# A change to a kernel

A Trainium2 kernel in raw Bass. Each change is traced through the code before it is run; then its result is given, and at the end why.

## The inputs

From the reference program:

~~~python
kernel_name = 'mk_conv_attn_hybrid_d4_conv_nchw256_r4_712b72'
~~~

The reference program's inputs, by name, type and shape:

~~~text
x: float32 [32, 64, 16, 16]
L0_conv_W: float32 [64, 4]
L0_conv_b: float32 [64]
L1_conv_Wq: float32 [64, 64]
L1_conv_bq: float32 [64]
L1_conv_Wkv: float32 [128, 64]
L1_conv_bkv: float32 [128]
L1_conv_Wproj: float32 [64, 64]
L1_conv_bproj: float32 [64]
L1_conv_dwc_w: float32 [8, 1, 5, 5]
L1_conv_dwc_b: float32 [8]
L1_conv_scale_param: float32 [1, 1, 64]
L2_attn_fc_w: float32 [64, 64]
L2_attn_fc_b: float32 [64]
L2_attn_score_w: float32 [64]
L2_ffn_gate_w: float32 [64, 16]
L2_ffn_gate_b: float32 [16]
L2_ffn_w1: float32 [16, 64, 128]
L2_ffn_w2: float32 [16, 64, 128]
L2_ffn_w3: float32 [16, 128, 64]
L3_attn_qkv_w: float32 [64, 1024]
L3_attn_qkv_b: float32 [1024]
L3_attn_lunchbox: float32 [64, 32]
L3_attn_proj_w: float32 [512, 64]
L3_attn_proj_b: float32 [64]
L3_ffn_gate_w: float32 [64, 16]
L3_ffn_gate_b: float32 [16]
L3_ffn_w1: float32 [16, 64, 128]
L3_ffn_w2: float32 [16, 64, 128]
L3_ffn_w3: float32 [16, 128, 64]
~~~

## The kernel

This version passes the check below. Parts that the changes do not touch are left out, as marked.

~~~python
# ... lines 1 to 4 stand in the diff
F32 = mybir.dt.float32
F32R = mybir.dt.float32r
ALU = mybir.AluOpType
ACT = mybir.ActivationFunctionType
AX = mybir.AxisListType
B, C, HH, WW = 32, 64, 16, 16
N = HH * WW
P = 128
Q = B // 2
NT = Q * 2 * 2
NH, HD = 8, C // 8
KS = 5
E, HID = 16, 128
H3 = 8
G = 4
# ... lines 20 to 24 left out
    def then(ins):
        n[0] += 1
        ins.then_inc(sem, 1)
        eng.wait_ge(sem, n[0])
    return then
def bcast(ap, shape):
    return ap.to_broadcast(shape)
def stage_norm(nc, sem, A, K, Xc, xn, wqkv, brow, rows2, wproj, rowk, epsv):
    with ExitStack() as st:
        def sb(name, shape, dt=F32):
            return st.enter_context(nc.sbuf_tensor(name, shape, dt))
        ps = st.enter_context(nc.psum_tensor("n_ps", [P, 8, BANK], F32))
# ... lines 37 to 61 left out
        with nc.Block() as block:
            @block.sync
            def _(sp):
# ... lines 65 to 78 left out
            def _(pool):
# ... lines 80 to 90 left out
            def _(act):
# ... lines 92 to 96 left out
                act.dma_start(K["ident"][:], A["k_ident"]).then_inc(big_w, 16)
                for half in range(2):
                    act.dma_start(w1[0:C, half, :], A["L1_conv_Wq"]).then_inc(big_w, 16)
                    act.dma_start(w1[C:P, half, :], A["L1_conv_Wkv"][0:C, :]).then_inc(big_w, 16)
                    act.dma_start(w2[0:C, half, :], A["L1_conv_Wkv"][C:2 * C, :]).then_inc(big_w, 16)
                    act.dma_start(w2[C:P, half, :], A["L1_conv_Wproj"]).then_inc(big_w, 16)
# ... lines 103 to 115 left out
            def _(pe):
# ... lines 117 to 122 left out
                pe.transpose(ps[:, 1, P:2 * P], w2[:].rearrange("p a c -> p (a c)"), K["ident"][:]).then_inc(wt_ready, 1)
# ... lines 124 to 130 left out
            def _(dve):
# ... lines 132 to 169 left out
                for b2 in range(2):
                    rows = slice(b2 * C, b2 * C + C)
# ... lines 172 to 190 left out
def stage_qkv(nc, sem, A, K, xn, wqkv, brow, rows2, rowk, epsv, QKf, V, FM, S):
    with ExitStack() as st:
        def sb(name, shape, dt=F32):
            return st.enter_context(nc.sbuf_tensor(name, shape, dt))
        ps = st.enter_context(nc.psum_tensor("q_ps", [P, 8, BANK], F32))
# ... lines 196 to 210 left out
        def rows(ap):
            return ap.rearrange("p (r c) -> p r c", c=C)
        with nc.Block() as block:
            @block.sync
            def _(sp):
# ... lines 216 to 219 left out
            def _(pe):
# ... lines 221 to 253 left out
            def _(act):
                def square(g):
                    if g >= 2:
                        act.wait_ge(cubed, g - 1)
                        act.wait_ge(norms, 2 * (g - 2) + 1)
                    act.activation(S[:, g % 2], part(QK, g), ACT.Square).then_inc(squared, 1)
# ... lines 260 to 264 left out
                def root(g):
                    act.wait_ge(norms, 2 * g + 2)
                    r = slice(g * QG * 8, (g + 1) * QG * 8)
                    act.activation(n2[:, r], n2[:, r], ACT.Sqrt).then_inc(roots, 1)
                    act.activation(n6[:, r], n6[:, r], ACT.Sqrt).then_inc(roots, 1)
# ... lines 270 to 318 left out
            def _(pool):
# ... lines 320 to 326 left out
            def _(dve):
# ... lines 328 to 350 left out
def stage_attend(nc, sem, A, K, Xc, QKf, V, FM, wproj, X, WR, XD, zeros, zeroed, weights_in):
    with ExitStack() as st:
        def sb(name, shape, dt=F32):
            return st.enter_context(nc.sbuf_tensor(name, shape, dt))
        ps = st.enter_context(nc.psum_tensor("a_ps", [P, 8, BANK], F32))
# ... lines 356 to 369 left out
        with nc.Block() as block:
            @block.sync
            def _(sp):
# ... lines 373 to 378 left out
                for part in range(PARTS):
                    rows = XD[part][0:NSB].rearrange("(p a) c -> p a c", p=P)
                    sp.dma_start(rows, zeros[:, 0:SB * C].unsqueeze(1).to_broadcast(rows.shape)).then_inc(zeroed, 16)
            @block.tensor
            def _(pe):
# ... lines 384 to 437 left out
            def _(act):
# ... lines 439 to 448 left out
            def _(pool):
# ... lines 450 to 456 left out
            def _(dve):
# ... lines 458 to 484 left out
class LayerNorm:
    def __init__(self, nc, sem, st, tag, X, out, done, room=None, sq=None):
        self.X, self.out, self.done = X, out, done
        self.xm = st.enter_context(nc.sbuf_tensor(tag + "xm", [P, Q, 2, 2 * C], F32))[:] if room is None else room
# ... lines 489 to 494 left out
    def flat(self, t, g):
        g %= t.shape[1] // QG
        return t[:, g * QG:(g + 1) * QG].rearrange("p q a c -> p (q a c)")
    def rows(self, t, g):
        return self.flat(t, g).rearrange("p (r c) -> p r c", c=C)
# ... lines 500 to 507 left out
    def center(self, dve, g):
        dve.wait_ge(self.mean_done, g + 1)
        dve.tensor_tensor(self.rows(self.xm, g), self.rows(self.X, g),
                          self.cols(self.mean, g).unsqueeze(2).to_broadcast([P, NT // G, C]),
                          ALU.add).then_inc(self.centered, 1)
    def square(self, act, g):
        act.wait_ge(self.centered, g + 1)
        if g >= 2:
            act.wait_ge(self.var_done, g - 1)
        act.activation(self.sq[:, g % 2], self.flat(self.xm, g), ACT.Square).then_inc(self.squared, 1)
    def root(self, act, g):
        act.wait_ge(self.var_done, g + 1)
        act.activation(self.cols(self.var, g), self.cols(self.var, g), ACT.Sqrt).then_inc(self.sd_done, 1)
    def scalar(self, act):
        for g in range(G + 1):
            if g < G:
                self.square(act, g)
            if g >= 1:
                self.root(act, g - 1)
    def sum(self, dve, then, g):
# ... lines 528 to 530 left out
    def variance(self, dve, then, g):
# ... lines 532 to 535 left out
    def normalize(self, dve, then, g):
# ... lines 537 to 541 left out
    def part_scalar(self, act, part):
        for g in (2 * part, 2 * part + 1):
            self.square(act, g)
        for g in (2 * part, 2 * part + 1):
            self.root(act, g)
    def part_vector(self, dve, then, part, more=lambda g: None):
        groups = (2 * part, 2 * part + 1)
        for step in (self.sum, lambda dve, then, g: self.center(dve, g), self.variance, self.normalize):
            for g in groups:
                step(dve, then, g)
        for g in groups:
            more(g)
    def vector(self, dve, then):
        for g in range(G + 3):
            if g < G:
                self.sum(dve, then, g)
            if 0 <= g - 2 < G:
                self.variance(dve, then, g - 2)
            if 0 <= g - 3 < G:
                self.normalize(dve, then, g - 3)
# ... lines 562 to 567 left out
def plain_norm_out(ln_of, xn):
    def out(g):
        ln, k = ln_of(), NT // G
        return [(ln.rows(ln.xm if xn is None else xn, g), ln.rows(ln.xm, g), ln.r[:, g * k:(g + 1) * k].unsqueeze(2).to_broadcast([P, k, C]))]
    return out
def stage_pool(nc, sem, A, K, X, LW):
    with ExitStack() as st:
        def sb(name, shape, dt=F32):
            return st.enter_context(nc.sbuf_tensor(name, shape, dt))
        ps = st.enter_context(nc.psum_tensor("p_ps", [P, 8, BANK], F32))
        H = sb("p_h", [P, Q, 2, 2 * C])
# ... lines 579 to 596 left out
        exp_in, exp_out, a_ready, spread, scanned = (sem("p_" + n) for n in ("xi", "xo", "ar", "sp", "sc"))
        weighed = [sem(f"p_wg{par}") for par in range(2)]
        ln = LayerNorm(nc, sem, st, "p_", X, plain_norm_out(lambda: ln, H), normed)
        def by_batch(t, par):
            return t[:, :, par, :].rearrange("p q (b c) -> p c q b", b=2)
        with nc.Block() as block:
# ... lines 603 to 611 left out
            def _(sp):
# ... lines 613 to 622 left out
            def _(pool):
# ... lines 624 to 631 left out
            def _(pe):
                pe.wait_ge(loaded, 96)
                pe.transpose(ps[:, 7, 0:C], wf[:].rearrange("p a c -> p (a c)"), K["ident"][0:C, 0:C]).then_inc(w_mm, 1)
# ... lines 635 to 654 left out
            def _(act):
                ln.scalar(act)
                for k in range(Q // 2):
                    act.wait_ge(ht_mm, k + 1)
                    act.copy(HT[:, 4 * k:4 * k + 4].rearrange("p a n -> p (a n)"), ps[:, k % 2, :]).then_inc(ht_ev, 1)
                for k in range(Q // 2):
                    act.wait_ge(fc_mm, k + 1)
                    act.activation(QT[:, 4 * k:4 * k + 4].rearrange("p a n -> p (a n)"), ps[:, 2 + k % 2, :],
                                   ACT.Tanh, bias=fb[:]).then_inc(tanh_done, 1)
# ... lines 664 to 666 left out
                for par in range(2):
                    act.copy(AE[:, par].rearrange("p (c b) -> p c b", b=B),
                             co[:, par, 0:1, :].to_broadcast([P, C, B])).then_inc(spread, 1)
            @block.vector
            def _(dve):
                then = counter(dve, own_v)
                ln.vector(dve, then)
                dve.wait_ge(w_mm, 1)
                dve.wait_ge(zeroed, 2)
                for b2 in range(2):
                    rows = slice(b2 * C, b2 * C + C)
                    dve.tensor_copy(wbd[rows, b2, :], ps[rows, 7, 0:C]).then_inc(w_ev, 1)
# ... lines 679 to 699 left out
                for par in range(2):
                    dve.wait_ge(spread, par + 1)
# ... lines 702 to 705 left out
SB = 4
SBT = (2 * P + E * (SB - 1)) // SB
TS = SBT * SB
PARTS = 2
TH = NT // PARTS
UNIT = 2
BSB = P // UNIT
BS = BSB * SB
NU = -(-((TH * SBT + E * (BSB - 1)) // BSB) // UNIT)
# ... lines 715 to 723 stand in the diff
            return kept.enter_context(nc.sbuf_tensor(L + name, shape, dt))
        self.nc, self.A, self.K, self.X, self.L, self.WR, self.XD, self.YD = nc, A, K, X, L, WR, XD, YD
        self.mx = sb("mx", [P, PARTS, 6, TH])
        self.slot = sb("slot", [P, PARTS, 2, TH], I32)
        self.place = sb("place", [P, PARTS, TH], I32)
        self.owner = sb("owner", [P, PARTS, NBLK], I32)
        self.gw, self.gb = sb("gw", [P, E]), sb("gb", [P, E])
# ... lines 731 to 735 left out
        self.tr_mm, self.tr_ev, self.lg_mm, self.lg_out, self.exp_in, self.exp_out = sems("tm", "te", "lm", "lv", "xi", "xo")
        self.counted, self.ranked, self.owned, self.chosen, self.placed, self.slotted = sems(
            "cn", "rk", "ow", "ch", "pl", "sl")
        self.apart, self.hot_out, self.sorted, self.xs_out = sems("ap", "ho", "so", "xv")
        self.scattered = sems(*(f"sc{j}" for j in range(NX)))
        self.gathered = sems(*(f"ga{j}" for j in range(PARTS * 4)))
        self.ln = LayerNorm(nc, sem, kept, L, X, plain_norm_out(lambda: self.ln, None), self.normed, room=0, sq=0)
    def tiles_room(self, st, tag, parts):
        self.ln.xm = st.enter_context(self.nc.sbuf_tensor(self.L + tag + "xm", [P, len(parts) * Q // PARTS, 2, 2 * C], F32))[:]
        self.xs = st.enter_context(self.nc.sbuf_tensor(self.L + tag + "xs", [SBT, NX, SB * C], F32))
        for part in parts:
            tiles = self.ln.xm.rearrange("p q a (b c) -> p (q a b) c", b=2)
            self.XN[part] = tiles[:, part % len(parts) * TH:(part % len(parts) + 1) * TH]
    def routing_room(self, st, tag, ps, sq=None):
        def sb(name, shape, dt=F32):
            return st.enter_context(self.nc.sbuf_tensor(self.L + tag + name, shape, dt))
        self.ps = ps
        self.ln.sq = sb("sq", [P, 2, QG * 4 * C])[:] if sq is None else sq
        self.XT = sb("xt", [P, 4, 4 * P])
        full = [P, TH, E]
        self.lg, self.key, self.one1 = sb("lg", full), sb("key", full), sb("one1", full)
        self.tot = sb("tot", full, F32R)
        self.pn, self.lcs, self.gb_, self.off, self.goff = (sb(n, full) for n in ("pn", "lcs", "gbase", "off", "goff"))
        self.pe, self.cum, self.nbk = (sb(n, [P, E, TH]) for n in ("pe", "cum", "nbk"))
        self.first, self.delta, self.turn = sb("first", [P, TH, E + 1]), sb("delta", [P, TH, E + 2]), sb("turn", [P, TH, E + 1])
# ... lines 761 to 769 stand in the diff
        def sems(*names):
            return [sem(self.L + n) for n in names]
        self.GY = [(outlives or st).enter_context(self.nc.sbuf_tensor(f"{self.L}gy{h}", [P, 2, TH, C], F32))
                   for h in range(PARTS - 1)] + self.GY[-1:]
        self.xb = sb("xb", [P, 4, SB * C])
        self.xc = sb("xc", [P, 2, 2, P])
        self.wr = sb("wr", [P, 3, UNIT, 2 * HID])
        self.gate = sb("gate", [P, 2, 2, BS])
        self.hid = sb("hid", [P, 2, UNIT, 2, P])
        self.yb = sb("yb", [P, 4, SB * C])
# ... lines 780 to 782 left out
        self.turned, self.xc_out, self.up, self.silu, self.prod, self.down, self.y_out = sems(
            "bt", "bx", "bu", "si", "pr", "bd", "yo")
    def load_gate(self, sp):
        for k in range(2):
            sp.dma_start(self.gw[k * C:(k + 1) * C, :], self.A[self.L + "_gate_w"]).then_inc(self.g_loaded, 16)
        sp.dma_start(self.gb[:], self.A[self.L + "_gate_b"].rearrange("(a c) -> a c", a=1).to_broadcast([P, E])
                     ).then_inc(self.g_loaded, 16)
    def landed(self, eng, part):
        for j in range(NX):
            eng.wait_ge(self.scattered[j], 16 * (part + 1) * (TH // NX))
    def sync(self, sp):
        def load(n):
            part = n // NU
            if n % NU == 0:
# ... lines 797 to 799 left out
            rows = self.XD[part][0:NSB].rearrange("(n p) c -> n p c", p=P)
            sp.dma_start(self.xb[:, n % 4], rows[n % NU]).then_inc(self.x_in[n % 4], 16)
        def store(n):
            sp.wait_ge(self.y_out, n + 1)
            rows = self.YD[n // NU].rearrange("(n p s) c -> n p (s c)", p=P, s=SB)
            sp.dma_start(rows[n % NU], self.yb[:, n % 4]).then_inc(self.stored[n % 4], 16)
        for n in range(PARTS * NU + 4):
            if n < PARTS * NU:
# ... lines 808 to 810 left out
        for j in range(4):
            sp.wait_ge(self.stored[j], 16 * ((PARTS * NU + 3 - j) // 4))
    def scatter(self, pool, part):
        pool.wait_ge(self.placed, part + 1)
        for i in range(TH):
            t = part * TH + i
            pool.wait_ge(self.xs_out, t // 2 + 1)
            pool.indirect_dma_start(self.XD[part], bass.IndirectOffsetOnAxis(self.place[0:SBT, part, i:i + 1], 0),
                                    self.xs[:, t % NX], None).then_inc(self.scattered[t % NX], 16)
    def gather(self, pool, part):
        if part < PARTS - 1:
            pool.wait_ge(self.slotted, part + 1)
            for j in range(4):
                pool.wait_ge(self.stored[j], 16 * (((part + 1) * NU + 3 - j) // 4))
        for t in range(TH):
            for k in range(2):
# ... lines 827 to 867 stand in the diff
        owners = self.owner[0:1, n // NU, n % NU * UNIT + b0:n % NU * UNIT + b1]
        _, found = self.nc.values_load_multi_w_load_instructions(owners, engines=[engine], min_val=0, max_val=E - 1)
        return found
    def stage(self, eng, engine, copy, n, b0, b1, done):
        found = self.experts(eng, engine, n, b0, b1)
        if n >= 3:
            eng.wait_ge(self.up, n - 2)
        for b in range(b0, b1):
            ins = copy(self.wr[:, n % 3, b], self.WR[:, bass.ds(found[b - b0], 1), 0:2 * HID].rearrange("p a w -> p (a w)"))
        ins.then_inc(done, 1)
# ... lines 878 to 888 stand in the diff
            pe.wait_ge(self.w_act, n + 1)
            pe.wait_ge(self.w_dve, n + 1)
            if n >= 2:
                pe.wait_ge(self.prod, n - 1)
            for b in range(UNIT):
                for w in range(2):
                    for half in range(2):
                        rows = slice(half * C, (half + 1) * C)
                        ins = pe.matmul(ps[:, 2 + n % 2 * 2 + half, w * BS + b * P:w * BS + (b + 1) * P],
                                        self.wr[rows, n % 3, b, w * HID:(w + 1) * HID],
# ... lines 899 to 911 stand in the diff
        found = {}
        for n in range(-2, last):
            if n + 2 < last:
                found[n + 2] = self.experts(pe, mybir.EngineType.PE, n + 2, 0, UNIT)
                turn(n + 2)
            if 0 <= n + 1 < last:
# ... lines 918 to 957 stand in the diff
                act.wait_ge(self.prod, n - 1)
            bank = 2 + n % 2 * 2
            act.activation(self.gate[:, n % 2], ps[:, bank:bank + 2, 0:BS], ACT.Silu).then_inc(self.silu, 1)
        last = PARTS * NU
        for n in range(-2, last):
            if n + 2 < last:
                tokens(n + 2)
# ... lines 965 to 1072 stand in the diff
            dve.wait_ge(self.silu, n + 1)
            if n >= 2:
                dve.wait_ge(self.down, n - 1)
            bank = 2 + n % 2 * 2
            parts = "p h (b c) -> p h b c"
            dve.tensor_tensor(self.hid[:, n % 2].rearrange("p b h c -> p h b c"), self.gate[:, n % 2].rearrange(parts, c=P),
                              ps[:, bank:bank + 2, BS:2 * BS].rearrange(parts, c=P), ALU.mult).then_inc(self.prod, 1)
        def result(n):
# ... lines 1081 to 1087 stand in the diff
        for n in range(2):
            weights(n)
        product(0)
        for n in range(last):
            if n + 2 < last:
                weights(n + 2)
# ... lines 1094 to 1099 stand in the diff
    def combine_quarter(self, dve, then, part, j):
        TQ = TH // 4
        dve.wait_ge(self.gathered[part * 4 + j], 16 * 2 * TQ)
        t0 = part * TH + j * TQ
        x = self.X[:].rearrange("p q a (b c) -> p (q a b) c", b=2)[:, t0:t0 + TQ]
        for k in range(2):
            y = self.GY[part][:, k, j * TQ:(j + 1) * TQ]
            share = self.mx[:, part, 4 + k, j * TQ:(j + 1) * TQ].unsqueeze(2).to_broadcast([P, TQ, C])
            then(dve.tensor_tensor(y, y, share, ALU.mult))
            then(dve.tensor_tensor(x, x, y, ALU.add))
def stage_mixture(nc, sem, mix, first, ready, weights_in, outlives=None):
    with ExitStack() as st:
        ps = st.enter_context(nc.psum_tensor(mix.L + "ps", [P, 8, BANK], F32))
# ... lines 1113 to 1119 stand in the diff
                if not first:
                    mix.load_gate(sp)
                mix.sync(sp)
            @block.gpsimd
            def _(pool):
                pool.wait_ge(*ready)
                for part in range(first, PARTS):
                    mix.scatter(pool, part)
                for part in range(PARTS - 1):
# ... lines 1129 to 1151 stand in the diff
def load_linear(sp, A, LW, loaded, zeroed):
    for k in range(2):
        rows = slice(k * C, (k + 1) * C)
        sp.dma_start(LW["wraw"][rows].rearrange("p a c -> p (a c)"), A["L3_attn_qkv_w"]).then_inc(loaded, 16)
        bias = A["L3_attn_qkv_b"].rearrange("(s h d) -> s d h", s=2, d=C)
        sp.dma_start(LW["bq"][rows], bias[0], allow_slow_non_contiguous=True).then_inc(loaded, 16)
        sp.dma_start(LW["bv"][rows], bias[1], allow_slow_non_contiguous=True).then_inc(loaded, 16)
        sp.dma_start(LW["lb"][rows], A["L3_attn_lunchbox"]).then_inc(loaded, 16)
# ... lines 1160 to 1163 left out
def stage_linear(nc, sem, A, K, X, WR, weights_in, LW, mix, mix_next):
# ... lines 1165 to 1169 left out
    with ExitStack() as st:
        def sb(name, shape, dt=F32):
            return st.enter_context(nc.sbuf_tensor("l_" + name, shape, dt))
        ps = st.enter_context(nc.psum_tensor("l_ps", [P, 8, BANK], F32))
# ... lines 1174 to 1188 left out
        def out(g):
            k = NT // G
            pairs = []
            for par in range(2):
                src = ln.xm[:, g % 2 * QG:(g % 2 + 1) * QG, par, :].rearrange("p q (b c) -> p q b c", b=2)
                dst = xn[:, g % 2 * 2 * QG:(g % 2 + 1) * 2 * QG, par, :].rearrange("p (q b) c -> p q b c", b=2)
                r = ln.r[:, g * k:(g + 1) * k].rearrange("p (q a b) -> p q a b", a=2, b=2)[:, :, par, :]
                pairs.append((dst, src, r.unsqueeze(3).to_broadcast([P, QG, 2, C])))
            return pairs
        ln = LayerNorm(nc, sem, st, "l_", X, out, normed,
                       room=xT[:].rearrange("p b n -> p (b n)").rearrange("p (q a c) -> p q a c", a=2, c=2 * C))
        mix_next.tiles_room(st, "l", range(1))
        with ExitStack() as room:
            mix_next.routing_room(room, "l", ps[:], sq=ln.sq)
        vh = sb("vh", [P, 2, H3, BC * P], F32R)
        vl = sb("vl", [P, 2, H3, BC * P], F32R)
        with nc.Block() as block:
            @block.sync
            def _(sp):
# ... lines 1208 to 1210 left out
            def _(pool):
# ... lines 1212 to 1214 left out
            def _(pe):
# ... lines 1216 to 1239 left out
                def project(k, step):
                    half, jj = step // 4, step % 4
                    if jj == 0:
                        if k >= 2:
                            pe.wait_ge(o_ev, 4 * (k - 1))
                        pe.wait_ge(vl_done, k * H3 + (half + 1) * H3 // 2)
# ... lines 1246 to 1265 left out
                def next_tokens():
                    pe.wait_ge(mix_next.tr_ev, TH // 8)
# ... lines 1268 to 1285 left out
            def _(act):
                def high(k, h):
# ... lines 1288 to 1291 left out
                    act.copy(vh[:, k % 2, h], vg[:, n % 4]).then_inc(vh_done, 1)
                def out_rows(k, half):
                    act.wait_ge(o_mm, 2 * k + half + 1)
# ... lines 1295 to 1297 left out
                    for par in range(2):
                        act.activation(oT[:, k % 2, :, par, 4 * half:4 * half + 4, :].rearrange("p b h m -> p h b m"),
                                       src[:, par], ACT.Identity, bias=pbias[:]).then_inc(o_ev, 1)
                def tokens(part):
                    ln.part_scalar(act, part)
                    for k in range(part * KP, (part + 1) * KP):
                        act.wait_ge(xt_mm, k + 1)
                        act.copy(xT[:, 4 * (k % KP):4 * (k % KP) + 4].rearrange("p b n -> p (b n)"), ps[:, k % 2, :]).then_inc(xt_ev, 1)
# ... lines 1306 to 1317 left out
            def _(dve):
                then = counter(dve, own_v)
                def prepare():
                    then(dve.memset(wv[:], 0.0))
                    for k in range(2):
                        rows = slice(k * C, (k + 1) * C)
                        dve.tensor_copy(wv[rows, :, k, :], wraw[rows, H3:2 * H3, :]).then_inc(w_ready, 1)
                    dve.tensor_copy(wq[:], wraw[:, 0:H3, :].unsqueeze(2).to_broadcast([P, H3, 2, C])).then_inc(w_ready, 1)
                    then(dve.tensor_copy(pw[:, :, 0, :], praw[:]))
                    dve.tensor_tensor(pw[:, :, 1, :], praw[:], pw[:, :, 0, :].bitcast(F32), ALU.subtract).then_inc(w_ready, 1)
                    then(dve.tensor_reduce(ls[:], lb[:], AX.X, ALU.add))
                    then(dve.tensor_scalar(ls[:], ls[:], SCALE, None, ALU.mult))
                    then(dve.tensor_scalar(bq[:], bq[:], float(N), None, ALU.mult))
# ... lines 1331 to 1383 left out
def stage_out(nc, sem, K, X, out, mix):
    with ExitStack() as st:
        ps = st.enter_context(nc.psum_tensor("o_ps", [P, 4, BANK], F32))
# ... lines 1387 to 1389 left out
        with nc.Block() as block:
            @block.gpsimd
            def _(pool):
                mix.gather(pool, PARTS - 1)
            @block.tensor
            def _(pe):
# ... lines 1396 to 1407 left out
            def _(act):
# ... lines 1409 to 1411 left out
            def _(dve):
# ... lines 1413 to 1416 left out
            def _(sp):
# ... lines 1418 to 1421 left out
def build(nc, A, out):
    with ExitStack() as ctx:
        def sb(name, shape, dt=F32):
            return ctx.enter_context(nc.sbuf_tensor(name, shape, dt))
# ... lines 1426 to 1433 left out
        X = sb("X", [P, Q, 2, 2 * C])
        K = {"ident": sb("ident", [P, P]), "iota": sb("iota", [P, NBLK]), "iotap": sb("iotap", [P, 1]),
             "fill": sb("fill", [P, TH]), "reset": sb("reset", [P, E * TH]), "fresh": sb("fresh", [P, TH * E]),
             "slots": sb("slots", [P, TS]), "dump": sb("dump", [P, TH]),
             "upper": sb("upper", [P, P], F32R), "ones": sb("ones", [P, P], F32R)}
        XD = [nc.dram_tensor(f"blocks_x{h}", (NSB + TH * SBT, SB * C), F32, kind="Internal").ap() for h in range(PARTS)]
        YD = [nc.dram_tensor(f"blocks_y{h}", (NBLK * BS, C), F32, kind="Internal").ap() for h in range(PARTS)]
        zeroed, weights_in = nc.alloc_semaphore(name="zeroed"), nc.alloc_semaphore(name="weights_in")
        with ExitStack() as st:
            def tmp(name, shape, dt=F32):
                return st.enter_context(nc.sbuf_tensor(name, shape, dt))
# ... lines 1445 to 1477 left out
def shape_constants():
# ... lines 1479 to 1496 left out
    slots = SB * np.arange(SBT)[None, :] + np.arange(SB)[:, None]
# ... lines 1498 to 1514 left out
def kernel(**inputs):
# ... lines 1516 to 1519 left out
    for name, a in [(n, inputs[n]) for n in _INS] + list(shape_constants().items()):
        a = np.ascontiguousarray(a)
        arrays[f"in_{name}"] = a
        A[name] = nc.dram_tensor(f"in_{name}", a.shape, mybir.dt.from_np(a.dtype), kind="ExternalInput").ap()
# ... lines 1524 to 1527 left out
~~~

## The check

Each version is built for the chip and then run in the instruction-level simulator with its race detector on. The run must end, and the outputs must be finite and agree with the reference within bounds. A version can fail by a data race, a semaphore race, a deadlock, NaN or inf, wrong values, a read of memory that it has not written, or a refusal by the build. The simulator fills memory that was never written with NaN and refuses most reads of bytes that still belong to an earlier tile.

## Change 1, to the kernel above

~~~diff
--- before.py
+++ after.py
@@ -1,4 +1,5 @@
 from contextlib import ExitStack
+from itertools import chain
 import numpy as np
 import concourse.bass as bass
 from concourse import mybir
@@ -715,9 +716,23 @@
 NBLK = NU * UNIT
 NSB = NBLK * BSB
 NX = 8
+NH = 8
 WC = 2 * HID + C
 ROUND = 1.5 * 2.0 ** 23
 I32 = mybir.dt.int32
+def run(steps):
+    for _ in steps:
+        pass
+def weave(main, side, at, until=None):
+    done = 0
+    for n, _ in enumerate(main):
+        while done < len(at) and at[done] <= n:
+            next(side, None)
+            done += 1
+        if n == until:
+            return
+def spread(first, steps, count):
+    return [first + i * steps // count for i in range(count)]
 class Mixture:
     def __init__(self, nc, sem, kept, A, K, X, L, WR, XD, YD, GY_last):
         def sb(name, shape, dt=F32):
@@ -761,9 +776,9 @@
         self.blk = sb("blk", [P, 3, E])
         self.own = sb("own", [P, NBLK, E])
         self.ownf = sb("ownf", [P, NBLK])
-        self.slotf, self.mid = sb("slotf", [P, 4, TH]), sb("mid", [P, 2, TH])
+        self.slotf, self.mid = sb("slotf", [P, 4, TH]), sb("mid", [P, PARTS, 2, TH])
         self.bits = sb("bits", [P, 3, 2, TH], I32)
-        self.ab, self.hot = sb("ab", [P, 4, TS]), sb("hot", [P, 4, TS])
+        self.ab, self.hot = sb("ab", [P, NH, TS]), sb("hot", [P, NH, TS])
     def blocks_room(self, st, sem, outlives):
         def sb(name, shape, dt=F32):
             return st.enter_context(self.nc.sbuf_tensor(self.L + name, shape, dt))
@@ -827,41 +842,51 @@
                 pool.indirect_dma_start(self.GY[part][:, k, t], None, self.YD[part],
                                         bass.IndirectOffsetOnAxis(self.slot[:, part, k, t:t + 1], 0)
                                         ).then_inc(self.gathered[part * 4 + t // (TH // 4)], 16)
-    def route_tensor(self, pe, part, between=lambda: None):
+    def turn_tensor(self, pe, part):
         ps, K = self.ps, self.K
         for k in range(4 * part, 4 * part + 4):
             pe.wait_ge(self.normed, k // 2 + 1)
-            if k >= 2:
+            if k % 4 >= 2:
                 pe.wait_ge(self.tr_ev, k - 1)
             for u in range(4):
                 i = 8 * (k % 4) + 2 * u
-                ins = pe.transpose(ps[:, k % 2, u * P:(u + 1) * P],
+                ins = pe.transpose(ps[:, 6 + k % 2, u * P:(u + 1) * P],
                                    self.XN[part][:, i:i + 2].rearrange("p t c -> p (t c)"), K["ident"][:])
             ins.then_inc(self.tr_mm, 1)
+            yield
         pe.wait_ge(self.g_loaded, 48)
-        if part:
-            pe.wait_ge(self.lg_out, part)
+        pe.wait_ge(self.tr_ev, 4 * part + 4)
         for i in range(TH):
-            pe.wait_ge(self.tr_ev, 4 * part + i // 8 + 1)
             half = slice(i % 2 * C, (i % 2 + 1) * C)
-            ins = pe.matmul(ps[:, 2 + i % 2, i // 2 * E:(i // 2 + 1) * E],
+            ins = pe.matmul(ps[:, 6 + i % 2, i // 2 * E:(i // 2 + 1) * E],
                             self.XT[half, i // 8, i // 2 % 4 * P:(i // 2 % 4 + 1) * P], self.gw[half], start=True, stop=True)
-        ins.then_inc(self.lg_mm, 1)
-        between()
+            if i == TH - 1:
+                ins.then_inc(self.lg_mm, 1)
+            if i % 8 == 7:
+                yield
+    def rank_tensor(self, pe, part):
+        ps, K = self.ps, self.K
         pe.wait_ge(self.counted, part + 1)
         m = self.tot[:].rearrange("p t e -> p (t e)")
         pe.matmul(ps[:, 6, :], K["upper"][:], m, start=True, stop=True)
         pe.matmul(ps[:, 7, :], K["ones"][:], m, start=True, stop=True).then_inc(self.ranked, 1)
+        yield
+    def sort_bank(self, t):
+        return 4 + 2 * (t // TH) + t // 2 % 2
+    def sort_tensor(self, pe, part):
+        pe.wait_ge(self.placed, part + 1)
         for t in range(part * TH, (part + 1) * TH):
             pe.wait_ge(self.hot_out, t + 1)
-            if t % 2 == 0 and t >= 4:
+            if t % 2 == 0 and t % TH >= 4:
                 pe.wait_ge(self.xs_out, t // 2 - 1)
             for s in range(SB):
                 c0 = t % 2 * SB * C + s * C
-                ins = pe.matmul(ps[0:SBT, 4 + t // 2 % 2, c0:c0 + C], self.hot[:, t % 4, s * SBT:(s + 1) * SBT],
+                ins = pe.matmul(self.ps[0:SBT, self.sort_bank(t), c0:c0 + C], self.hot[:, t % NH, s * SBT:(s + 1) * SBT],
                                 self.XN[part][:, t % TH], start=True, stop=True)
             ins.then_inc(self.sorted, 1)
-        pe.wait_ge(self.xs_out, (part + 1) * TH // 2)
+            if t % TH == TH - 1 and part == 0:
+                pe.wait_ge(self.xs_out, TH // 2)
+            yield
     def experts(self, eng, engine, n, b0, b1):
         if n % NU == 0:
             eng.wait_ge(self.owned, n // NU + 1)
@@ -878,11 +903,11 @@
     def tensor(self, pe):
         ps, K = self.ps, self.K
         def turn(n):
-            if n >= 2:
-                pe.wait_ge(self.xc_out, n - 1)
+            if n >= 1:
+                pe.wait_ge(self.xc_out, n)
             pe.wait_ge(self.x_in[n % 4], 16 * (n // 4 + 1))
             for s in range(2):
-                ins = pe.transpose(ps[:, n % 2, s * P:(s + 1) * P], self.xb[:, n % 4, s * P:(s + 1) * P], K["ident"][:])
+                ins = pe.transpose(ps[:, 0, s * P:(s + 1) * P], self.xb[:, n % 4, s * P:(s + 1) * P], K["ident"][:])
             ins.then_inc(self.turned, 1)
         def up(n):
             pe.wait_ge(self.xc_out, n + 1)
@@ -899,13 +924,13 @@
                                         self.xc[rows, n % 2, :, b * BSB:(b + 1) * BSB], start=True, stop=True)
             ins.then_inc(self.up, 1)
         def down(n, found):
-            if n >= 2:
-                pe.wait_ge(self.y_out, n - 1)
+            if n >= 1:
+                pe.wait_ge(self.y_out, n)
             pe.wait_ge(self.prod, n + 1)
             for b in range(UNIT):
                 for half in range(2):
                     c0 = (2 * b + half) * C
-                    ins = pe.matmul(ps[:, 6 + n % 2, c0:c0 + C], self.hid[:, n % 2, b, half],
+                    ins = pe.matmul(ps[:, 1, c0:c0 + C], self.hid[:, n % 2, b, half],
                                     self.WR[:, bass.ds(found[b], 1), 2 * HID:WC], start=True, stop=True)
             ins.then_inc(self.down, 1)
         last = PARTS * NU
@@ -918,40 +943,52 @@
                 up(n + 1)
             if n >= 0:
                 down(n, found.pop(n))
-    def route_scalar(self, act, part, between=lambda: None):
-        ln, ps = self.ln, self.ps
-        ln.part_scalar(act, part)
+                yield
+    def norm_scalar(self, act, part):
+        for g in (2 * part, 2 * part + 1):
+            self.ln.square(act, g)
+            yield
+        for g in (2 * part, 2 * part + 1):
+            self.ln.root(act, g)
+            yield
+    def turn_scalar(self, act, part):
         for k in range(4 * part, 4 * part + 4):
             act.wait_ge(self.tr_mm, k + 1)
             if part:
                 act.wait_ge(self.lg_mm, part)
-            act.copy(self.XT[:, k % 4], ps[:, k % 2, :]).then_inc(self.tr_ev, 1)
-        between()
+            act.copy(self.XT[:, k % 4], self.ps[:, 6 + k % 2, :]).then_inc(self.tr_ev, 1)
+            yield
+    def exp_scalar(self, act, part):
         act.wait_ge(self.exp_in, part + 1)
         act.activation(self.mx[:, part, 3], self.mx[:, part, 2], ACT.Exp).then_inc(self.exp_out, 1)
+        yield
+    def sort_scalar(self, act, part, lag):
         def rows(pair):
             act.wait_ge(self.sorted, 2 * pair + 2)
             for t in (2 * pair, 2 * pair + 1):
                 if t >= NX:
                     act.wait_ge(self.scattered[t % NX], 16 * (t // NX))
-            act.copy(self.xs[:, 2 * pair % NX:2 * pair % NX + 2].rearrange("p t c -> p (t c)"), ps[0:SBT, 4 + pair % 2, :]
-                     ).then_inc(self.xs_out, 1)
+            act.copy(self.xs[:, 2 * pair % NX:2 * pair % NX + 2].rearrange("p t c -> p (t c)"),
+                     self.ps[0:SBT, self.sort_bank(2 * pair), :]).then_inc(self.xs_out, 1)
         act.wait_ge(self.chosen, part + 1)
         for t in range(part * TH, (part + 1) * TH):
-            if t >= 4:
-                act.wait_ge(self.hot_out, t - 3)
-            act.activation(self.ab[:, t % 4], self.K["slots"][:], ACT.Abs, bias=self.mid[:, 0, t % TH:t % TH + 1]
+            if t >= NH:
+                act.wait_ge(self.hot_out, t - NH + 1)
+            act.activation(self.ab[:, t % NH], self.K["slots"][:], ACT.Abs, bias=self.mid[:, part, 0, t % TH:t % TH + 1]
                            ).then_inc(self.apart, 1)
-            if t % 2 and t % TH > 2:
-                rows(t // 2 - 1)
-        rows((part + 1) * TH // 2 - 1)
+            if t % 2 and t % TH > 2 * lag:
+                rows(t // 2 - lag)
+            yield
+        for pair in range((part + 1) * TH // 2 - lag, (part + 1) * TH // 2):
+            rows(pair)
+            yield
     def scalar(self, act):
         ps = self.ps
         def tokens(n):
             act.wait_ge(self.turned, n + 1)
             if n >= 2:
                 act.wait_ge(self.up, n - 1)
-            act.copy(self.xc[:, n % 2].rearrange("p s n -> p (s n)"), ps[:, n % 2, 0:2 * P]).then_inc(self.xc_out, 1)
+            act.copy(self.xc[:, n % 2].rearrange("p s n -> p (s n)"), ps[:, 0, 0:2 * P]).then_inc(self.xc_out, 1)
         def silu(n):
             act.wait_ge(self.up, n + 1)
             if n >= 2:
@@ -965,108 +1002,159 @@
                 self.stage(act, mybir.EngineType.Activation, act.copy, n + 2, 0, UNIT // 2, self.w_act)
             if 0 <= n + 1 < last:
                 silu(n + 1)
-    def route_vector(self, dve, then, part, between=lambda: None):
-        ln, ps, K, mx = self.ln, self.ps, self.K, self.mx
+            if n >= 0:
+                yield
+    def prepare(self, dve, then):
+        dve.memset(self.delta[:, :, 0:1], 0.0)
+        then(dve.tensor_copy(self.delta[:, :, E + 1], self.K["dump"][:]))
+    def norm_vector(self, dve, then, part):
+        ln = self.ln
+        groups = (2 * part, 2 * part + 1)
+        for step in (ln.sum, lambda dve, then, g: ln.center(dve, g), ln.variance, ln.normalize):
+            for g in groups:
+                step(dve, then, g)
+                yield
+    def choose_vector(self, dve, then, part):
+        ps, K = self.ps, self.K
         full = [P, TH, E]
-        lg, key, one1, blk = self.lg, self.key, self.one1, self.blk
+        lg, key, one1 = self.lg, self.key, self.one1
         iota = K["iota"][:, 0:E].unsqueeze(1).to_broadcast(full)
-        if part == 0:
-            dve.memset(self.delta[:, :, 0:1], 0.0)
-            then(dve.tensor_copy(self.delta[:, :, E + 1], K["dump"][:]))
-        elif self.fresh_room:
-            dve.memset(self.delta[:, :, 0:1], 0.0)
-            then(dve.tensor_copy(self.delta[:, :, E + 1], K["dump"][:]))
-        ln.part_vector(dve, then, part)
-        between()
-        m = mx[:, part]
+        m = self.mx[:, part]
         def wide(k):
             return m[:, k].unsqueeze(2).to_broadcast(full)
         if part == 0:
             dve.wait_ge(self.g_loaded, 48)
         dve.wait_ge(self.lg_mm, part + 1)
-        both = ps[:, 2:4, 0:TH // 2 * E].rearrange("p a (t e) -> p t a e", e=E)
-        dve.tensor_tensor(lg[:].rearrange("p (t a) e -> p t a e", a=2), both,
-                          self.gb[:].unsqueeze(1).unsqueeze(1).to_broadcast([P, TH // 2, 2, E]), ALU.add).then_inc(self.lg_out, 1)
-        dve.wait_ge(self.lg_out, part + 1)
+        both = ps[:, 6:8, 0:TH // 2 * E].rearrange("p a (t e) -> p t a e", e=E)
+        then(dve.tensor_tensor(lg[:].rearrange("p (t a) e -> p t a e", a=2), both,
+                               self.gb[:].unsqueeze(1).unsqueeze(1).to_broadcast([P, TH // 2, 2, E]), ALU.add))
+        yield
         for k, one in ((0, one1), (1, key)):
             then(dve.tensor_reduce(m[:, k], lg[:], AX.X, ALU.max))
             then(dve.tensor_tensor(key[:], lg[:], wide(k), ALU.is_equal))
+            yield
             then(dve.scalar_tensor_tensor(out=key[:], in0=key[:], scalar=-64.0, in1=iota,
                                           op0=ALU.mult, op1=ALU.add))
             then(dve.tensor_reduce(m[:, 5], key[:], AX.X, ALU.min))
+            yield
             if k == 1:
                 dve.tensor_tensor(m[:, 2], m[:, 1], m[:, 0], ALU.subtract).then_inc(self.exp_in, 1)
             then(dve.tensor_tensor(one[:], key[:], wide(5), ALU.is_equal))
             if k == 0:
                 then(dve.scalar_tensor_tensor(out=lg[:], in0=one1[:], scalar=-BIG, in1=lg[:],
                                               op0=ALU.mult, op1=ALU.add))
+                yield
         dve.tensor_tensor(self.tot[:], one1[:], key[:], ALU.add).then_inc(self.counted, 1)
+        yield
+    def place_vector(self, dve, then, part):
+        ps, K, m = self.ps, self.K, self.mx[:, part]
+        full = [P, TH, E]
+        flat = "p t e -> p (t e)"
+        lg, blk = self.lg, self.blk
+        ones = ((0, self.one1), (1, self.key))
         dve.wait_ge(self.ranked, part + 1)
-        flat = "p t e -> p (t e)"
         rank, count = (ps[:, 6 + k, :].rearrange("p (t e) -> p t e", e=E) for k in range(2))
         pn, lcs, gbase = self.pn, self.lcs, self.gb_
         first, delta = self.first, self.delta
         then(dve.tensor_scalar(pn[:], count, 0.5 * (SB - 1), 1.0 / SB, ALU.add, ALU.mult))
         then(dve.tensor_scalar(pn[:], pn[:], ROUND, None, ALU.add))
+        yield
         dve.tensor_scalar(self.pe[:].rearrange("p e t -> p t e"), pn[:], -ROUND, None, ALU.add)
         then(dve.tensor_scalar(pn[:], pn[:], -ROUND, None, ALU.add))
+        yield
         then(dve.tensor_tensor_scan(lcs[:].rearrange(flat), K["fresh"][:], pn[:].rearrange(flat), 0.0, ALU.mult, ALU.add))
         then(dve.tensor_tensor(first[:, :, 0:E], lcs[:], pn[:], ALU.subtract))
+        yield
         dve.tensor_copy(first[:, :, E], lcs[:, :, E - 1])
         then(dve.scalar_tensor_tensor(out=self.off[:], in0=first[:, :, 0:E], scalar=float(SB), in1=rank,
                                       op0=ALU.mult, op1=ALU.add))
         sl = self.slotf
-        for k, one in ((0, one1), (1, key)):
+        for k, one in ones:
             then(dve.tensor_tensor(lg[:], one[:], self.off[:], ALU.mult))
             then(dve.tensor_reduce(sl[:, k], lg[:], AX.X, ALU.add))
-        mid = self.mid
+            yield
+        mid = self.mid[:, part]
         then(dve.tensor_tensor(mid[:, 0], sl[:, 0], sl[:, 1], ALU.add))
         then(dve.tensor_scalar(mid[:, 0], mid[:, 0], -0.5, None, ALU.mult))
         then(dve.tensor_tensor(mid[:, 1], sl[:, 0], sl[:, 1], ALU.max))
         dve.tensor_tensor(mid[:, 1], mid[:, 1], mid[:, 0], ALU.add).then_inc(self.chosen, 1)
         dve.wait_ge(self.chosen, part + 1)
+        yield
         then(dve.tensor_tensor_scan(self.cum[:].rearrange("p e t -> p (e t)"), K["reset"][:],
                                     self.pe[:].rearrange("p e t -> p (e t)"), 0.0, ALU.mult, ALU.add))
         then(dve.tensor_tensor(self.nbk[:], self.cum[:, :, TH - 1:TH].to_broadcast([P, E, TH]),
                                K["fill"][:].unsqueeze(1).to_broadcast([P, E, TH]), ALU.is_gt))
+        yield
         then(dve.tensor_reduce(blk[:, 0], self.nbk[:], AX.X, ALU.add))
         then(dve.tensor_tensor_scan(blk[:, 1], K["ones"][:, 0:E].bitcast(F32), blk[:, 0], 0.0, ALU.mult, ALU.add))
         then(dve.tensor_tensor(blk[:, 2], blk[:, 1], blk[:, 0], ALU.subtract))
+        yield
         then(dve.tensor_tensor(gbase[:], self.cum[:].rearrange("p e t -> p t e"), pn[:], ALU.subtract))
         then(dve.scalar_tensor_tensor(out=gbase[:], in0=blk[:, 2].unsqueeze(1).to_broadcast(full), scalar=float(BSB),
                                       in1=gbase[:], op0=ALU.mult, op1=ALU.add))
+        yield
+        then(dve.scalar_tensor_tensor(out=self.goff[:], in0=gbase[:], scalar=float(SB), in1=rank, op0=ALU.mult, op1=ALU.add))
         then(dve.tensor_tensor(delta[:, :, 1:E + 1], gbase[:], first[:, :, 0:E], ALU.subtract))
+        yield
         then(dve.tensor_tensor(self.turn[:], delta[:, :, 1:E + 2], delta[:, :, 0:E + 1], ALU.subtract))
         then(dve.scalar_tensor_tensor(out=self.turn[:], in0=first[:], scalar=K["iotap"][:], in1=self.turn[:],
                                       op0=ALU.is_le, op1=ALU.mult))
+        yield
         then(dve.tensor_reduce(sl[:, 2], self.turn[:], AX.X, ALU.add))
         dve.tensor_scalar(self.place[:, part], sl[:, 2], K["iotap"][:], None, ALU.add).then_inc(self.placed, 1)
-        for t in range(part * TH, (part + 1) * TH):
-            dve.wait_ge(self.apart, t + 1)
-            if t >= 4:
-                dve.wait_ge(self.sorted, t - 3)
-            dve.tensor_scalar(self.hot[:, t % 4], self.ab[:, t % 4], mid[:, 1, t % TH:t % TH + 1], None, ALU.is_equal
-                              ).then_inc(self.hot_out, 1)
+        yield
         wide_b = [P, NBLK, E]
         then(dve.tensor_tensor(self.own[:], blk[:, 1].unsqueeze(1).to_broadcast(wide_b),
                                K["iota"][:].unsqueeze(2).to_broadcast(wide_b), ALU.is_le))
         then(dve.tensor_reduce(self.ownf[:], self.own[:], AX.X, ALU.add))
         dve.tensor_scalar(self.owner[:, part], self.ownf[:], float(E - 1), None, ALU.min).then_inc(self.owned, 1)
-        then(dve.scalar_tensor_tensor(out=self.goff[:], in0=gbase[:], scalar=float(SB), in1=rank, op0=ALU.mult, op1=ALU.add))
-        for k, one in ((0, one1), (1, key)):
+        yield
+    def sort_vector(self, dve, part):
+        for t in range(part * TH, (part + 1) * TH):
+            dve.wait_ge(self.apart, t + 1)
+            if t >= NH:
+                dve.wait_ge(self.sorted, t - NH + 1)
+            dve.tensor_scalar(self.hot[:, t % NH], self.ab[:, t % NH], self.mid[:, part, 1, t % TH:t % TH + 1], None,
+                              ALU.is_equal).then_inc(self.hot_out, 1)
+            yield
+    def slot_vector(self, dve, then, part):
+        lg, sl, bits, m = self.lg, self.slotf, self.bits, self.mx[:, part]
+        for k, one in ((0, self.one1), (1, self.key)):
             then(dve.tensor_tensor(lg[:], one[:], self.goff[:], ALU.mult))
             then(dve.tensor_reduce(sl[:, 2 + k], lg[:], AX.X, ALU.add))
-        bits = self.bits
+            yield
         then(dve.tensor_copy(bits[:, 0], sl[:, 2:4]))
         dve.tensor_scalar(bits[:, 1], bits[:, 0], 2, 7, ALU.bitwise_and, ALU.logical_shift_left)
         dve.tensor_scalar(bits[:, 2], bits[:, 0], 7, 2, ALU.logical_shift_right, ALU.bitwise_and)
+        yield
         then(dve.tensor_scalar(bits[:, 0], bits[:, 0], 0x7ffffefd, None, ALU.bitwise_and))
         then(dve.tensor_tensor(bits[:, 0], bits[:, 0], bits[:, 1], ALU.bitwise_or))
         dve.tensor_tensor(self.slot[:, part], bits[:, 0], bits[:, 2], ALU.bitwise_or).then_inc(self.slotted, 1)
+        yield
         dve.wait_ge(self.exp_out, part + 1)
         then(dve.tensor_scalar(m[:, 4], m[:, 3], 1.0, None, ALU.add))
         then(dve.reciprocal(m[:, 4], m[:, 4]))
         then(dve.tensor_tensor(m[:, 5], m[:, 3], m[:, 4], ALU.mult))
+        yield
+    def route_tensor(self, pe, part, between=lambda: None):
+        run(self.turn_tensor(pe, part))
+        between()
+        run(self.rank_tensor(pe, part))
+        run(self.sort_tensor(pe, part))
+    def route_scalar(self, act, part, between=lambda: None):
+        run(self.norm_scalar(act, part))
+        run(self.turn_scalar(act, part))
+        between()
+        run(self.exp_scalar(act, part))
+        run(self.sort_scalar(act, part, 1))
+    def route_vector(self, dve, then, part, between=lambda: None):
+        self.prepare(dve, then)
+        run(self.norm_vector(dve, then, part))
+        between()
+        run(self.choose_vector(dve, then, part))
+        run(self.place_vector(dve, then, part))
+        run(self.sort_vector(dve, part))
+        run(self.slot_vector(dve, then, part))
     def vector(self, dve, then):
         ps = self.ps
         def product(n):
@@ -1081,7 +1169,7 @@
             dve.wait_ge(self.down, n + 1)
             if n >= 4:
                 dve.wait_ge(self.stored[n % 4], 16 * (n // 4))
-            dve.tensor_copy(self.yb[:, n % 4], ps[:, 6 + n % 2, 0:SB * C]).then_inc(self.y_out, 1)
+            dve.tensor_copy(self.yb[:, n % 4], ps[:, 1, 0:SB * C]).then_inc(self.y_out, 1)
         def weights(n):
             self.stage(dve, mybir.EngineType.DVE, dve.tensor_copy, n, UNIT // 2, UNIT, self.w_dve)
         last = PARTS * NU
@@ -1094,6 +1182,7 @@
             if n + 1 < last:
                 product(n + 1)
             result(n)
+            yield
     def combine(self, dve, then, part):
         for j in range(4):
             self.combine_quarter(dve, then, part, j)
@@ -1113,7 +1202,6 @@
         mix.blocks_room(st, sem, outlives)
         mix.tiles_room(st, "m", range(first, PARTS))
         mix.routing_room(st, "m", ps[:])
-        mix.fresh_room = first > 0
         with nc.Block() as block:
             @block.sync
             def _(sp):
@@ -1129,23 +1217,62 @@
                     mix.gather(pool, part)
             @block.tensor
             def _(pe):
-                for part in range(first, PARTS):
-                    mix.route_tensor(pe, part)
+                if first:
+                    side = chain(mix.turn_tensor(pe, 1), mix.rank_tensor(pe, 1), mix.sort_tensor(pe, 1))
+                    at = [6, 6, 7, 7, 9, 9, 10, 10] + [14] + spread(19, 6, TH)
+                else:
+                    run(mix.turn_tensor(pe, 0))
+                    run(mix.rank_tensor(pe, 0))
+                    weave(mix.sort_tensor(pe, 0), mix.turn_tensor(pe, 1), [19, 20, 21, 22, 27, 28, 29, 30])
+                    side = chain(mix.rank_tensor(pe, 1), mix.sort_tensor(pe, 1))
+                    at = [5] + spread(14, 11, TH)
                 pe.wait_ge(*weights_in)
-                mix.tensor(pe)
+                units = mix.tensor(pe)
+                weave(units, side, at, NU - 3)
+                run(side)
+                run(units)
             @block.scalar
             def _(act):
-                for part in range(first, PARTS):
-                    mix.route_scalar(act, part)
+                if first:
+                    side = chain(mix.norm_scalar(act, 1), mix.turn_scalar(act, 1), mix.exp_scalar(act, 1),
+                                 mix.sort_scalar(act, 1, 5))
+                    at = [2, 2, 4, 4] + [6, 7, 7, 8] + [14] + spread(17, 6, TH) + [24] * 5
+                else:
+                    run(mix.norm_scalar(act, 0))
+                    run(mix.turn_scalar(act, 0))
+                    run(mix.exp_scalar(act, 0))
+                    weave(mix.sort_scalar(act, 0, 3), chain(mix.norm_scalar(act, 1), mix.turn_scalar(act, 1)),
+                          [6, 7, 13, 14] + [22, 23, 24, 25])
+                    side = chain(mix.exp_scalar(act, 1), mix.sort_scalar(act, 1, 3))
+                    at = [5] + spread(12, 12, TH) + [24] * 3
                 act.wait_ge(*weights_in)
-                mix.scalar(act)
+                units = mix.scalar(act)
+                weave(units, side, at, NU - 3)
+                run(side)
+                run(units)
             @block.vector
             def _(dve):
                 then = counter(dve, mix.own_v)
-                for part in range(first, PARTS):
-                    mix.route_vector(dve, then, part)
+                mix.prepare(dve, then)
+                if first:
+                    side = chain(mix.norm_vector(dve, then, 1), mix.choose_vector(dve, then, 1),
+                                 mix.place_vector(dve, then, 1), mix.sort_vector(dve, 1), mix.slot_vector(dve, then, 1))
+                    at = [0, 0, 1, 1, 3, 3, 5, 5] + [11, 11, 11, 12, 12, 12, 13] + [15] * 4 + [16] * 4 + [17] * 5
+                    at += spread(18, 6, TH) + [24] * 5
+                else:
+                    run(mix.norm_vector(dve, then, 0))
+                    run(mix.choose_vector(dve, then, 0))
+                    run(mix.place_vector(dve, then, 0))
+                    run(mix.slot_vector(dve, then, 0))
+                    weave(mix.sort_vector(dve, 0), mix.norm_vector(dve, then, 1), [0, 1, 2, 3, 8, 9, 15, 16])
+                    side = chain(mix.choose_vector(dve, then, 1), mix.place_vector(dve, then, 1),
+                                 mix.sort_vector(dve, 1), mix.slot_vector(dve, then, 1))
+                    at = [0, 0, 1, 1, 2, 2, 3] + spread(6, 7, 13) + spread(13, 11, TH) + [24] * 5
                 dve.wait_ge(*weights_in)
-                mix.vector(dve, then)
+                units = mix.vector(dve, then)
+                weave(units, side, at, NU - 3)
+                run(side)
+                run(units)
                 if outlives is None:
                     for part in range(PARTS - 1):
                         mix.combine(dve, then, part)
~~~

### Trace

1. Diff hunks in order.
- `chain`, `run`, `weave`, `spread` are added, and `NH = 8` is set again.
- `mid` gains a PARTS axis; `ab` and `hot` go from 4 to 8 slots.
- `route_tensor` splits into `turn_tensor` (transposes and logits, banks 6/7), `rank_tensor` (6/7) and `sort_tensor` (4/5 for part 0, 6/7 for part 1). The `lg_out` waits go.
- `tensor`: `turn` uses only bank 0 and `down` only bank 1, with tighter waits on `xc_out` and `y_out`; it yields per unit.
- `route_scalar` and `route_vector` split into generators; `goff` moves before `placed`; `sort_scalar` gets a `lag`.
- `scalar` and `vector` yield per unit; `fresh_room` goes.
- `stage_mixture` weaves part 1 routing into the block units through the `at` lists, with branches for `first` set and not set.

2. Constants: NT = 16*2*2 = 64 and TH = 32. SBT = (256+48)//4 = 76 and TS = 304. BSB = 64, and NU = ceil(ceil((32*76+16*63)/64)/2) = ceil(54/2) = 27. NU - 3 = 24, and `last` = 54. `ab` and `hot` grow by 2*4*304*4 = 9728 bytes per partition. The SBUF total cannot be formed, because most allocations of `build` are left out.

3. Names: `NH` was already 8, from `NH, HD = 8, C // 8`. The local `spread` semaphore of `stage_pool` hides the new function only inside that stage. Neither breaks anything.

4. Do banks 6/7 carry transposes, logits and ranks without overlap? Logits start after `pe.wait_ge(self.tr_ev, 4 * part + 4)`, so ACT's copies are finished. Ranks wait on `counted`, which DVE raises after reading the logits. Part 1 transposes come after `pe.wait_ge(self.placed, part + 1)` for part 0 has been passed, and the last read of `rank`, now `goff`, completes before `placed`. That also covers the removed `lg_out` wait. Part 1 sorting in 6/7 waits for `placed` 2. These uses are ordered.

5. Do units collide with sorting in banks 4/5? `up` writes banks 2 to 5. Part 0 sorting ends with `pe.wait_ge(self.xs_out, TH // 2)` before its last yield, so the banks are evacuated. Part 1 uses only 6/7. For banks 0 and 1, `pe.wait_ge(self.xc_out, n)` and `pe.wait_ge(self.y_out, n)` cover the previous reader.

6. Data reuse: `mid` is per part, so part 1 placement cannot overwrite what part 0's `hot` reads. For first = 0, `slot_vector(0)` finishes with `one1`, `key`, `goff` and `lg` before `choose_vector(1)` starts on the same DVE queue, with its `then` waits. The first and last columns of `delta` are filled once in `stage_mixture`, by `prepare`.

7. Now the unit loops, since each engine runs its stream in program order.
- PE iteration n issues `turn(n+2)`, `up(n+1)`, `down(n)`, then yields.
- ACT iteration n begins with `tokens(n+2)`, whose `act.wait_ge(self.turned, n + 1)` (argument n+2) needs `turn(n+2)`, from PE iteration n.
- DVE iteration n ends with `result(n)`, which needs `down(n)`.

So ACT or DVE side work placed after unit b needs PE to have issued its unit b. A PE side step placed after unit a may wait only on ACT or DVE side steps placed at b <= a.

8. Branch first = 0. Side lengths: PE 1+32, ACT 1+32+3, DVE 7+13+32+5; the lists match.
- `counted` comes at DVE 3, ranks at PE 5, the read of ranks at DVE 6.
- `chosen` comes at DVE 8 and ACT sorting starts at 12; `placed` comes at DVE 11 and PE sorting starts at 14.
- With lag 3, loop step 31 of `sort_scalar` evacuates local pair 12; pairs 13 to 15 are the tail, at ACT 24.
- PE local token 28 (pair 14) needs pair 12: ACT 12+372//32 = 23, PE 14+308//32 = 23.
- PE token 30 needs pair 13: ACT 24, PE 14+330//32 = 24.

This branch satisfies the rule.

9. Branch first = 1, early steps.
- DVE centers at 1, ACT squares at 2, DVE variance at 3, ACT roots at 4, DVE normalizes at 5, PE transposes at 6, 6, 7, 7.
- ACT copies at 6, 7, 7, 8; PE logits start at 9 and end at 10; DVE chooses from 11 to 13.
- PE ranks at 14, DVE places at 15 to 17, with `chosen` at 16 and `placed` at 17; ACT sorting starts at 17 and PE sorting at 19.

`ab` token 8 at ACT 17+48//32 = 18 needs `hot` token 0 at DVE 18, which is allowed.

10. Same branch, middle trip: PE local token 4 at 19+24//32 = 19 needs `rows` of local pair 0, issued at ACT step 11 (`t % TH > 10`), at 17+66//32 = 19. This closes too.

11. Same branch, end: how far does the ACT loop evacuate? At local token 31, t = 63 and `rows(t // 2 - lag)` is rows(31 - 5) = rows(26), local pair 10. Pairs 27 to 31 are left to `for pair in range((part + 1) * TH // 2 - lag, (part + 1) * TH // 2)`, and the ACT list puts those five steps at `[24] * 5`.

12. Which PE step needs pair 27? Local token 26 is t = 58: even, with 26 >= 4, so it executes `pe.wait_ge(self.xs_out, t // 2 - 1)`, that is, `xs_out` >= 28. The count includes 16 from part 0, so pairs 0 to 27 must be evacuated, and rows(27) must have run. PE side step number is 8+1+26 = 35, and its entry is 19 + 26*6//32 = 19 + 156//32 = 23.

13. Could ACT reach rows(27) while PE stands there? PE blocks after unit 23's yield, so it has issued turns up to `turn(25)`. ACT's loop steps end at 17+186//32 = 22, giving `xs_out` = 27. ACT completes unit 23, then in iteration 24 calls `tokens(26)`, waiting for `turned` >= 27. That needs `turn(26)`, which PE issues only in iteration 24, behind its blocked wait. The tail can be advanced only after ACT's unit 24 yields. The cycle is closed: PE waits on `xs_out` 28 and ACT waits on `turned` 27. No other engine increments either.

14. Is the branch used? The call of `stage_mixture` is left out. However, `stage_linear` receives `mix_next` and gives it rooms for `range(1)`, and `range(first, PARTS)` and `if not first: mix.load_gate(sp)` exist, so the second mixture is meant to run with first = 1. On that path the cycle needs no unlucky timing.

15. Remaining places: `load(27)` needs part 1's scatter, and `until` = 24 stops before `turn(27)`, so that design holds for first = 0. The overlay of the larger routing room with `vh` and `vl` depends on left-out sizes.

16. Ranking: the cycle of PE at unit 23 and ACT at unit 24 in the first = 1 branch arises on every schedule. A space refusal by the build remains only a possibility. The forecast is a deadlock in the second mixture.

Verdict before the run: it deadlocks (chance of passing: 4 in 100).

### Result

The version deadlocked.

~~~text
DeadlockException: Deadlock detected!
simulate(): machine quiescent with 21 timeline(s) still parked — deadlock:
  Core 0: ACT waits for PE, PE waits for ACT.
  Core 0: ACT is stuck at I-16168 (EventSemaphore, just before kernel.py:991): L3_ffnbt (Sem144) is 26 and must be >= 27. PE I-13758 (Matmult, kernel.py:910) would add 1, but comes 11 instructions after I-13732, where PE is stuck; 27 more instructions would add to it.
  Core 0: PE is stuck at I-13732 (Matmult, kernel.py:884): L3_ffnxv (Sem119) is 27 and must be >= 28. ACT I-16194 (TensorCopy, kernel.py:971) would add 1, but comes 10 instructions after I-16168, where ACT is stuck; 4 more instructions would add to it.
  Core 0: PL is stuck at I-11868 (RegisterMove, just before kernel.py:833): L3_ffnxv (Sem119) is 27 and must be >= 28. ACT I-16194 (TensorCopy, kernel.py:971) would add 1, but comes 10 instructions after I-16168, where ACT is stuck; 4 more instructions would add to it.
  Core 0: SP is stuck at I-11651 (EventSemaphore, just after kernel.py:820): L3_ffnsc0 (Sem120) is 112 and must be >= 128. PL I-11877 (DMACopy, kernel.py:833) would add 16, but comes 5 instructions after I-11868, where PL is stuck.
  Core 0: DVE is s
~~~

## Trying a fix

Steps 11 to 13 found this cycle: PE's `L3_ffnxv` 27 against 28 is the wait for `rows(27)`, and ACT's `L3_ffnbt` 26 against 27 is `tokens(26)`. PL and SP follow; DVE's line is cut. The first tail entry must be 23; its `sorted` 56 is ready.

~~~diff
--- before.py
+++ after.py
@@ -1237,5 +1237,5 @@
                     side = chain(mix.norm_scalar(act, 1), mix.turn_scalar(act, 1), mix.exp_scalar(act, 1),
                                  mix.sort_scalar(act, 1, 5))
-                    at = [2, 2, 4, 4] + [6, 7, 7, 8] + [14] + spread(17, 6, TH) + [24] * 5
+                    at = [2, 2, 4, 4] + [6, 7, 7, 8] + [14] + spread(17, 6, TH) + [23] + [24] * 4
                 else:
                     run(mix.norm_scalar(act, 0))
~~~

`rows(27)` now runs after ACT unit 23 and needs only PE local token 23, placed at 23. PE tokens 28 and 30 at 24 need pairs 28 and 29, which ACT evacuates at 24 after tokens 25 and 27. The list keeps its length and no allocation or bank changes. The remaining risk is a fault behind the deadlock, in units 25 to 53 or in `stage_out`, whose lines are partly left out. That risk is modest. Chance of passing: 88 in 100.

The patched version passed the check.

The run confirms that the deadlock is gone and shows no fault in units 25 to 53 or in `stage_out`; no chip ran the patched version. The patch cures the fault, and all five tail steps and the weaving stay. The forecast's "needs only PE local token 23" is false: `rows(27)` also waits for `scattered` 6 and 7 to reach 96. Its "must be 23" is too strict: holding PE local token 26 back to 24 would also break the cycle (not run).

## Why change 1 failed

The rule comes from the code: `weave` runs a side step only after its main unit yields, and each engine waits in program order. A side step may therefore wait only for work that its partner can issue without the unit that this step holds up. Before the change, all routing ran ahead of `mix.tensor` and `mix.scalar`, so no sorting wait stood between two units, and no sorting step that another engine waited for stood behind a unit.

A chip would hang too (not run): the Trainium skill's page on debugging hangs lists unsatisfiable semaphore waits as a cause.

The trace in hindsight. The forecast was right, and for the real cause. Steps 11 to 13 decided it, and they hold against the code and the message. In step 2 one figure is false: it rounds 3440/64 up to 54, but the inner `// BSB` in the line for `NU` rounds down to 53; ceil(53/2) is still 27, so no later step changes.

Step 14 rested on the left-out call of `stage_mixture`; the counts in the message settle that the `first` path is the one that hung. ACT stands in iteration 24, where its loop steps are over, and `L3_ffnxv` is 27, as a lag of 5 leaves it; the other branch, with a lag of 3, would have left 29. The space doubts of steps 2 and 15 rested on left-out allocations; the failing version built and ran, and the patched version, with the same allocations, passed.

To carry over. When side work is woven between pipelined units of several engines, compute for each cross-engine wait the unit after which producer and consumer are issued, tails of a lagged loop included. Here a PE side step after unit 23 waited for an ACT step placed after unit 24, which itself needed PE's unit 24.
